# A change to a kernel

A Trainium2 kernel in raw Bass. Each change is traced through the code before it is run; then its result is given, and at the end why.

## The inputs

From the reference program:

~~~python
kernel_name = 'mk_adaln_d1_jaxref_r8_610ca8'
~~~

The reference program's inputs, by name, type and shape:

~~~text
L0_attn_hidden_states: float32 [1, 1024, 512]
L0_attn_scales_q: float32 [4, 4096]
L0_attn_scales_k: float32 [4, 1024]
L0_attn_scales_v: float32 [4, 1024]
L0_attn_scales_o: float32 [32, 512]
L0_attn_qw_q: int32 [512, 4096]
L0_attn_qw_k: int32 [512, 1024]
L0_attn_qw_v: int32 [512, 1024]
L0_attn_qw_o: int32 [4096, 512]
L0_ffn_W_gate: float16 [1792, 512]
L0_ffn_W_up: float16 [1792, 512]
L0_ffn_W_down: float16 [512, 1792]
L0_c: float32 [1, 512]
L0_wmod: float32 [512, 3072]
~~~

## The kernel

This version passes the check below. Parts that the changes do not touch are left out, as marked.

~~~python
from contextlib import ExitStack
from concourse import mybir
ALU = mybir.AluOpType
ACT = mybir.ActivationFunctionType
AX = mybir.AxisListType
F32 = mybir.dt.float32
F32R = mybir.dt.float32r
BF16 = mybir.dt.bfloat16
F16 = mybir.dt.float16
I32 = mybir.dt.int32
P = 128
S, H = 1024, 512
NH, NKV, HD = 32, 8, 128
HPG = NH // NKV
M = 1792
KT = H // P
ST = S // P
QB = 512
NB = S // QB
TPB = QB // P
UNITS = NB * HPG
TILES = UNITS * TPB
# ... lines 23 to 27 left out
MT = M // P
# ... lines 29 to 31 left out
class Allocator:
    def __init__(self, nc, ctx):
        self.nc, self.ctx = nc, ctx
    def sbuf(self, name, shape, dt=F32):
        return self.ctx.enter_context(self.nc.sbuf_tensor(name, shape, dt))
    def sbuf_shared(self, name, shape, shared_shape=None):
        with self.nc.sbuf_tensor(name + "_place", shared_shape or shape, F32) as place:
            pass
        return self.sbuf(name, shape, F32R), place
    def psum(self, name, shape, dt=F32):
        return self.ctx.enter_context(self.nc.psum_tensor(name, shape, dt))
    def sem(self, name):
        return self.ctx.enter_context(self.nc.semaphore(name))
NU, NT = NKV * UNITS, NKV * TILES
AHEAD_Q = 3
# ... lines 47 to 59 left out
def all_outs():
    outs = []
    for n in range(NT):
        g, at = n // TILES, (n // TPB % UNITS, n % TPB)
        if g and at in OUT_EARLY:
            outs.append((n, TPB + OUT_EARLY.index(at)))
        if at in OUT_LATE:
            outs.append((n, OUT_LATE.index(at)))
    return outs
OUTS = all_outs()
# ... lines 70 to 74 left out
TURNS = {use: k for k, use in enumerate(all_turns())}
# ... lines 76 to 85 left out
def jobs_at(g, u):
    return [(g + LATER[kind], kind, h) for kind, h in JOBS_AT.get(u, ()) if g + LATER[kind] < NKV]
# ... lines 88 to 107 left out
for _job in JOBS_LIST:
    if _job[1] == "O":
        FULL_RANK[_job] = len(FULL_RANK)
    else:
# ... lines 112 to 118 stand in the diff
    ctx = ExitStack()
    with ctx:
        al = Allocator(nc, ctx)
        sbuf, psum, sem = al.sbuf, al.psum, al.sem
        cosT, sinT = sbuf("cosT", [P, S]), sbuf("sinT", [P, S])
        v_hi, v_lo = sbuf("v_hi", [P, ST, HD], F32R), sbuf("v_lo", [P, ST, HD], F32R)
# ... lines 125 to 127 left out
        wo_hi = [sbuf(f"wo_hi{h}", [P, H], F32R) for h in range(HPG)]
        wo_lo = [sbuf(f"wo_lo{h}", [P, H], F32R) for h in range(HPG)]
        w_int, w_scale = sbuf("w_int", [P, 2, H], I32), sbuf("w_scale", [P, H])
        w_full = sbuf("w_full", [P, H])
        s_cols = sbuf("s_cols", [P, KT, NKV * JOBS])
        qT_hi, qT_lo = sbuf("qT_hi", [P, 2, QB], F32R), sbuf("qT_lo", [P, 2, QB], F32R)
        q_raw = sbuf("q_raw", [P, 2, QB])
        k_sined, roped = sbuf("k_sined", [P, QB]), sbuf("roped", [P, QB])
        cosed, sined = gates[:, 0, :], gates[:, 1, :]
        probs = sbuf("probs", [P, 2, S])
        k_raw, v_raw = sbuf("k_raw", [P, NB, QB]), sbuf("v_raw", [P, NB, QB])
        (ctx_hi, w_shift), (ctx_lo, w_scale1) = (al.sbuf_shared(n, [P, HPG, QB]) for n in ("ctx_hi", "ctx_lo"))
        ctx_full = sbuf("ctx_full", [P, 2, QB])
        r_spread = z2
# ... lines 142 to 147 stand in the diff
        TURN, CTX, PROJ = [ps[:, 4, :], ps[:, 5, :]], ps[:, 6, :], ps[:, 7, :]
        KV_BANK = [ps[:, 1, :], ps[:, 3, :]]
        START_BANK = [ps[:, 0, :], ps[:, 1, :], ps[:, 2, :], ps[:, 6, :]]
        xn, s_rows = acc, k_sined
        mod1_rows = probs[:, 1, :].rearrange("p (a n) -> p a n", n=H)
        ln_stats, ln_mv, ln_var, ln_std, ln_rstd, ln_fix = columns
# ... lines 154 to 162 left out
        LAST_OUT = [TURN[0], TURN[1], PROJ, CTX]
        c_loaded, consts_loaded, tables_loaded = sem("c_loaded"), sem("consts_loaded"), sem("tables_loaded")
        shift_loaded, scale_loaded, s_rows_loaded = sem("shift_loaded"), sem("scale_loaded"), sem("s_rows_loaded")
        x_loaded = [sem(f"x_loaded{b}") for b in range(NB)]
        silu_done, ones_ready, s_turned, s_copied = (
            sem(n) for n in ("silu_done", "ones_ready", "s_turned", "s_copied"))
        shift_sums, scale_sums, mod1_ready, mod1_copied = (
            sem(n) for n in ("shift_sums", "scale_sums", "mod1_ready", "mod1_copied"))
        n1_stats, n1_aggr, n1_var, n1_std, n1_rstd, n1_xn, n1_turned = (
            sem("n1_" + n) for n in ("stats", "aggr", "var", "std", "rstd", "xn", "turned"))
        n1_z, n1_hi, n1_lo_even, n1_lo_odd = (sem("n1_" + n) for n in ("z", "hi", "lo_even", "lo_odd"))
        pT_zeroed, acc_zeroed = sem("pT_zeroed"), sem("acc_zeroed")
        w_loaded = [sem("w_loaded0"), sem("w_loaded1")]
        w_scale_loaded = sem("w_scale_loaded")
        w_cast, w_dequant, w_hi_done, w_lo_done = (sem(n) for n in ("w_cast", "w_dequant", "w_hi_done", "w_lo_done"))
        kv_quarter, kv_first, kv_sums = sem("kv_quarter"), sem("kv_first"), sem("kv_sums")
        k_swapped, q_swapped = sem("k_swapped"), sem("q_swapped")
        k_cos, k_sin, k_roped, k_hi_done, k_lo_done = (
            sem(n) for n in ("k_cos", "k_sin", "k_roped", "k_hi_done", "k_lo_done"))
        v_turned, v_hi_done, v_lo_done = sem("v_turned"), sem("v_hi_done"), sem("v_lo_done")
        q_quarter, q_first, q_sums = sem("q_quarter"), sem("q_first"), sem("q_sums")
        q_cos, q_sin, q_roped, q_hi_done, q_lo_done = (
            sem(n) for n in ("q_cos", "q_sin", "q_roped", "q_hi_done", "q_lo_done"))
# ... lines 186 to 191 stand in the diff
        mod2_loaded = [sem(f"mod2_loaded{kt}") for kt in range(KT)]
        mod2_sums, mod2_rows, mod2_steps = sem("mod2_sums"), sem("mod2_rows"), sem("mod2_steps")
        x_first_loaded, gates_copied = sem("x_first_loaded"), sem("gates_copied")
        residual_scaled, residual_added = sem("residual_scaled"), sem("residual_added")
        n2_stats, n2_aggr, n2_var, n2_std, n2_rstd, n2_xn, n2_turned = (
            sem("n2_" + n) for n in ("stats", "aggr", "var", "std", "rstd", "xn", "turned"))
        n2_z, n2_hi, n2_lo_even, n2_lo_odd = (sem("n2_" + n) for n in ("z", "hi", "lo_even", "lo_odd"))
# ... lines 199 to 217 left out
        def turned_parts(n, j0, nj):
            at, t = j0 + TPB * (1 - n // (HPG * TPB) % 2), n % TPB
# ... lines 220 to 230 left out
            return KV_BANK[1] if n % TILES < TILES // 2 and n // TILES + 1 < NKV else PROJ
        def pv_parts(n):
            unit, t = n // TPB - 1, n % TPB
            if unit < 0:
# ... lines 235 to 241 stand in the diff
            else:
                eng.wait_ge(q_sums, w * (KT - 1) + kt)
        def wait_kv_part(eng, g, item, kt):
            number = g * 2 * NB + item
# ... lines 246 to 265 left out
        def outs_upto(n):
            return sum(1 for k, _ in OUTS if k <= n)
        def split_slots(n):
            g, u, t, unit = place(n)
            at = {(3, 2): 0, (3, 3): 1, (4, 1): 2, (5, 1): 3, (7, 2): 4, (7, 3): 5}.get((u, t))
            if at is not None:
                return [g * UNITS + at]
            if g and (u, t) == (0, 1):
                return [g * UNITS - 2]
            if g and (u, t) == (1, 1):
                return [g * UNITS - 1]
            return []
# ... lines 278 to 288 left out
        def _(sp):
            def load_job(number):
# ... lines 291 to 294 left out
                sp.dma_start(w_int[:, slot, :], wjobs[g, JOB_ROW[kind] + h]).then_inc(w_loaded[slot], 16)
                if kind == "O":
                    if FULL_RANK[JOBS_LIST[number]]:
                        sp.wait_ge(w_dequant, FULL_RANK[JOBS_LIST[number]])
                    sp.dma_start(w_scale[:, :], sjobs[g, JWO + h].partition_broadcast(P)).then_inc(w_scale_loaded, 16)
            def wait_used(number):
                job = JOBS_LIST[number]
                if job[1] == "O":
                    sp.wait_ge(w_dequant, FULL_RANK[job] + 1)
                else:
                    sp.wait_ge(w_cast, CAST_RANK[job] + 1)
            def swap_halves(out, src, done):
                sp.dma_start(out[0:64, :], src[64:128, :]).then_inc(done, 16)
                sp.dma_start(out[64:128, :], src[0:64, :]).then_inc(done, 16)
            def k_swap(g, half):
                i = g * NB + half
                sp.wait_ge(kv_sums, (g * 2 * NB + half + 1) * (KT - 1))
                if i:
                    sp.wait_ge(k_roped, i)
                swap_halves(k_sined, k_raw[:, half, :], k_swapped)
            def q_swap(w):
                sp.wait_ge(q_sums, (w + 1) * (KT - 1))
                if w:
                    sp.wait_ge(q_roped, w)
                swap_halves(sined, q_raw[:, w % 2, :], q_swapped)
            def load_x(b, loaded):
                sp.dma_start(x[:, b * TPB:(b + 1) * TPB, :],
                             x_dram[b * QB:(b + 1) * QB, :].rearrange("(t p) n -> p t n", p=P)).then_inc(loaded[b], 16)
            def load_mod2(j, kt):
                col = MOD2[j][0]
                sp.dma_start(mod2_places[kt], wmod_dram[kt * P:(kt + 1) * P, col * H:(col + 1) * H])\
                    .then_inc(mod2_loaded[kt], 16)
            sp.dma_start(c_col[:, :], c_dram).then_inc(c_loaded, 16)
            for j, (w, loaded) in enumerate(((w_shift, shift_loaded), (w_scale1, scale_loaded))):
                sp.dma_start(w[:, :, :], wmod_dram[:, j * H:(j + 1) * H].rearrange("(t p) n -> p t n", p=P))\
                    .then_inc(loaded, 16)
            load_x(0, x_loaded)
            sp.dma_start(ident[:, :], ident_dram).then_inc(consts_loaded, 16)
            sp.dma_start(masks[:, :, :], masks_dram).then_inc(consts_loaded, 16)
            sp.dma_start(s_rows[0:NKV * JOBS, :], sjobs.rearrange("g k n -> (g k) n")).then_inc(s_rows_loaded, 16)
# ... lines 335 to 337 left out
            sp.dma_start(cosT[:, :], cos_dram).then_inc(tables_loaded, 16)
            sp.dma_start(sinT[:, :], sin_dram).then_inc(tables_loaded, 16)
# ... lines 340 to 348 left out
            q_swap(1)
            load_job(8)
            load_job(9)
            for n in range(NT):
# ... lines 353 to 360 stand in the diff
                            sp.wait_ge(mod2_sums, (j - 1) * KT + kt + 1)
                        elif kt == 0:
                            sp.wait_ge(scores_ready, TILES * (NKV - 1))
                        load_mod2(j, kt)
                for number in LOAD_AT.get(n, ()):
                    load_job(number)
                if n == NT - 2 * TPB:
                    sp.wait_ge(mod2_steps, 13)
                    sp.wait_ge(q_quarter, NU * KT)
                    for i in range(TPB):
                        sp.dma_start(x_first[i][:, :], x_dram[i * P:(i + 1) * P, :]).then_inc(x_first_loaded, 16)
            sp.wait_ge(side_done, 2 * NU)
            load_x(1, x_again)
            for s in range(2):
                sp.dma_start(raw[:, s, :], ffn_dram[s]).then_inc(raw_loaded[s], 16)
        @block.gpsimd
        def _(pool):
# ... lines 378 to 398 left out
            def k_sin_part(g, half):
                i = g * NB + half
                pool.wait_ge(k_swapped, 32 * (i + 1))
                pool.tensor_tensor(k_sined[:, :], k_sined[:, :], sinT[:, half_columns(half)], ALU.mult).then_inc(k_sin, 1)
# ... lines 403 to 407 left out
            def q_sin_part(w):
                pool.wait_ge(q_swapped, 32 * (w + 1))
                pool.tensor_tensor(sined, sined, sinT[:, q_columns(w)], ALU.mult).then_inc(q_sin, 1)
# ... lines 411 to 413 left out
                if w:
                    pool.wait_ge(q_lo_done, w)
                pool.tensor_tensor(roped[:, :], cosed, sined, ALU.add).then_inc(q_roped, 1)
            def q_lo_part(w):
# ... lines 418 to 423 stand in the diff
                                   ALU.subtract).then_inc(ctx_lo_done, 1)
            def residual(i):
                pool.wait_ge(out_added, len(OUTS) - TPB + i + 1)
                pool.tensor_tensor(acc[:, i, :], acc[:, i, :], gate_a, ALU.mult).then_inc(residual_scaled, 1)
# ... lines 428 to 452 left out
            q_sin_part(1)
            q_add(1)
            pool.memset(acc[:, :, :], 0.0).then_inc(acc_zeroed, 1)
            cast(JOBS_LIST[6])
# ... lines 457 to 472 stand in the diff
                elif job:
                    cast(job)
                if g == NKV - 1:
                    if (u, t) == (7, 0):
# ... lines 477 to 480 left out
                    if (u, t) == (7, 2):
                        residual(2)
                    if (u, t) == (7, 3):
                        residual(3)
# ... lines 485 to 490 stand in the diff
        @block.scalar
        def _(act):
            def wo_hi_part(job):
                g, _, h = job
                act.wait_ge(w_dequant, FULL_RANK[job] + 1)
                if g:
                    act.wait_ge(out_ready, outs_upto(g * TILES + 3 * TPB + 1))
                act.copy(wo_hi[h][:, :], w_full[:, :]).then_inc(w_hi_done, 1)
# ... lines 499 to 509 left out
            def q_hi(w):
                act.wait_ge(q_roped, w + 1)
                act.copy(qT_hi[:, w % 2, :], roped[:, :]).then_inc(q_hi_done, 1)
            def k_hi(g, half):
                act.wait_ge(k_roped, g * NB + half + 1)
                act.copy(kT_hi[:, half_of_keys(g, half)], k_raw[:, half, :]).then_inc(k_hi_done, 1)
            def v_hi_part(g, half):
                act.wait_ge(v_turned, g * NB + half + 1)
                act.copy(v_hi[:, half * TPB:(half + 1) * TPB, :].rearrange("p t d -> p (t d)"),
                         KV_BANK[1]).then_inc(v_hi_done, 1)
            def turn(n):
                unit, t = n // TPB, n % TPB
                if unit:
                    act.wait_ge(side_done, 2 * unit - 1 + t // 2)
                for c, (j0, nj) in enumerate(chunks_of(n)):
                    act.wait_ge(turn_ready, CHUNKS_UPTO[n] + c + 1)
                    act.copy(turned_parts(n, j0, nj)[0], chunk_view(n, c, nj)).then_inc(turn_hi, 1)
            def exponential(n):
                unit, t = n // TPB, n % TPB
# ... lines 529 to 538 stand in the diff
                if unit % HPG == 0 and unit:
                    g, u = unit // UNITS, unit % UNITS
                    act.wait_ge(out_ready, outs_upto(g * TILES + (u + 3) * TPB + 2))
                act.copy(ctx_hi[:, unit % HPG, :], ctx_full[:, unit % 2, :]).then_inc(ctx_hi_done, 1)
            def root(b):
# ... lines 544 to 546 left out
            def first_piece_hi(n):
                kt, c = piece_at(n)
                act.wait_ge(n1_z, n + 1)
                act.copy(hT_hi[:, kt, c], START_Z[n % KT]).then_inc(n1_hi, 1)
# ... lines 551 to 555 left out
            for kt in range(KT):
                turned = START_BANK[3][:, kt * rows:(kt + 1) * rows].rearrange("p (g k) -> p g k", k=JOBS)
                columns_out = s_cols[:, kt, :].rearrange("p (g k) -> p g k", k=JOBS)
                act.copy(columns_out[:, :, 0:JWQ], turned[:, :, 0:JWQ])
# ... lines 560 to 579 left out
            kv_first_part(0, 3, START_BANK[0])
            k_hi(0, 1)
            for n in range(NT):
                g, u, t, unit = place(n)
                if n >= 2:
# ... lines 585 to 592 stand in the diff
                        kv_first_part((n - 1) // TILES + 1, q // KT, KV_BANK[0])
                if t == 0 and unit + 1 < NU:
                    q_hi(unit + 1)
                if t == 1 and unit + AHEAD_Q < NU:
                    q_first_part(unit + AHEAD_Q, PROJ)
                if (u, t) == (3, 1) and g + 1 < NKV:
                    k_hi(g + 1, 0)
                if (u, t) == (0, 1) and g:
# ... lines 601 to 606 stand in the diff
            turn(NT - 2)
            ctx_hi_part(NU - 2)
            act.wait_ge(n2_var, 1)
            act.activation(ln_std[:, 0:TPB], ln_var[:, 0:TPB], ACT.Sqrt).then_inc(n2_std, 1)
            turn(NT - 1)
            r_copy(NU - 1)
            ctx_hi_part(NU - 1)
            for n in range(KT):
                act.wait_ge(n2_z, n + 1)
                act.copy(hT_hi[:, n, 0:QB], PIECE_Z[n]).then_inc(n2_hi, 1)
        @block.vector
        def _(dve):
            def dequant(job):
# ... lines 620 to 625 left out
                dve.scalar_tensor_tensor(out=w_full[:, :], in0=w_int[:, slot, :], scalar=-ZERO,
                                         in1=w_scale[:, :], op0=ALU.add, op1=ALU.mult).then_inc(w_dequant, 1)
            def q_sum(w, kt, bank):
                dve.wait_ge(q_quarter, w * KT + kt + 1)
                wait_q_part(dve, w, kt - 1)
                dve.scalar_tensor_tensor(out=q_raw[:, w % 2, :], in0=bank, scalar=q_scale(w, kt), in1=q_raw[:, w % 2, :],
                                         op0=ALU.mult, op1=ALU.add).then_inc(q_sums, 1)
            def kv_sum(g, item, kt, bank):
                dve.wait_ge(kv_quarter, (g * 2 * NB + item) * KT + kt + 1)
                wait_kv_part(dve, g, item, kt - 1)
                dve.scalar_tensor_tensor(out=kv_raw(item), in0=bank, scalar=kv_scale(g, item, kt), in1=kv_raw(item),
                                         op0=ALU.mult, op1=ALU.add).then_inc(kv_sums, 1)
            def q_cos_part(w):
                dve.wait_ge(q_sums, (w + 1) * (KT - 1))
                if w:
                    dve.wait_ge(q_roped, w)
                dve.tensor_tensor(cosed, q_raw[:, w % 2, :], cosT[:, q_columns(w)], ALU.mult).then_inc(q_cos, 1)
            def k_cos_part(g, half):
                dve.wait_ge(k_swapped, 32 * (g * NB + half + 1))
                dve.tensor_tensor(k_raw[:, half, :], k_raw[:, half, :], cosT[:, half_columns(half)],
                                  ALU.mult).then_inc(k_cos, 1)
# ... lines 647 to 656 left out
            def turn(n):
                for c, (j0, nj) in enumerate(chunks_of(n)):
                    hi, lo = turned_parts(n, j0, nj)
                    dve.wait_ge(turn_hi, CHUNKS_UPTO[n] + c + 1)
                    dve.tensor_tensor(lo, chunk_view(n, c, nj), f32(hi), ALU.subtract).then_inc(turn_lo, 1)
            def minimum(n):
                dve.wait_ge(scores_ready, n + 1)
                view = scores_view(n)
                dve.tensor_reduce(neg_max[:, n % 2:n % 2 + 1], view, AX.XY if len(view.shape) == 3 else AX.X,
# ... lines 666 to 679 stand in the diff
                if number == 0:
                    dve.wait_ge(acc_zeroed, 1)
                dve.tensor_tensor(acc[:, tile, :], src, acc[:, tile, :], ALU.add).then_inc(out_added, 1)
            def weigh(rows, kt, total, sums, count):
                if kt == 0:
                    dve.tensor_scalar(total, rows, c_silu[:, kt:kt + 1], None, ALU.mult).then_inc(sums, 1)
                else:
                    dve.wait_ge(sums, count)
                    dve.scalar_tensor_tensor(out=total, in0=rows, scalar=c_silu[:, kt:kt + 1], in1=total,
                                             op0=ALU.mult, op1=ALU.add).then_inc(sums, 1)
# ... lines 690 to 694 left out
            def gate_parts(j):
# ... lines 696 to 700 left out
                dve.tensor_scalar(work_a[:, :], rows, 0.0, 2.0, ALU.is_ge, ALU.mult).then_inc(mod2_steps, 1)
                dve.tensor_scalar(work_b[:, :], rows, -1.0, None, ALU.mult).then_inc(mod2_steps, 1)
            def gate_value(j):
# ... lines 704 to 708 left out
                dve.scalar_tensor_tensor(out=(gate_a, gate_b)[j], in0=work_a[:, :], scalar=-1.0, in1=work_b[:, :],
                                         op0=ALU.add, op1=ALU.mult).then_inc(mod2_steps, 1)
            def column_parts():
                every = ident[:, :].unsqueeze(1).to_broadcast([P, KT, P])
                for j, work in enumerate((work_a, work_b)):
# ... lines 714 to 716 left out
                    dve.tensor_tensor(work[:, :].rearrange("p (t n) -> p t n", n=P),
                                      MOD2_ROWS[j].rearrange("p (t n) -> p t n", n=P), every,
                                      ALU.mult).then_inc(mod2_steps, 1)
            def column_values():
                dve.wait_ge(mod2_steps, 10)
                dve.tensor_reduce(mod_cols[:, 2 * KT:3 * KT], work_a[:, :].rearrange("p (t n) -> p t n", n=P), AX.X,
# ... lines 723 to 726 left out
                dve.tensor_scalar(mod_cols[:, 3 * KT:4 * KT], mod_sum[:, :], 1.0, None, ALU.add).then_inc(mod2_steps, 1)
# ... lines 728 to 730 left out
            def mod2_work(u, t):
                if u < 2:
                    mod2_sum(u, t)
                elif u == 2:
                    for kt in {1: (0, 1), 2: (2,), 3: (3,)}.get(t, ()):
                        mod2_sum(2, kt)
                elif u == 3 and t < 2:
# ... lines 738 to 741 left out
                elif (u, t) == (3, 1):
                    gate_value(0)
                    gate_parts(1)
                elif (u, t) == (3, 2):
                    gate_value(1)
                elif (u, t) == (3, 3):
                    column_parts()
                elif (u, t) == (4, 0):
                    column_values()
                elif (u, t) == (7, 2):
                    second_stats(0)
                    second_stats(1)
                elif (u, t) == (7, 3):
                    second_stats(2)
            def tokens_first():
# ... lines 757 to 761 left out
                dve.tensor_tensor(fix, rstd, rstd, ALU.mult).then_inc(n2_rstd, 1)
                dve.wait_ge(n2_rstd, 2)
                dve.tensor_tensor(fix, fix, var, ALU.mult).then_inc(n2_rstd, 1)
                dve.wait_ge(n2_rstd, 3)
                dve.tensor_scalar(fix, fix, -0.5, 1.5, ALU.mult, ALU.add).then_inc(n2_rstd, 1)
                dve.wait_ge(n2_rstd, 4)
                dve.tensor_tensor(rstd, rstd, fix, ALU.mult).then_inc(n2_rstd, 1)
                dve.wait_ge(n2_rstd, 5)
                for i in range(TPB):
                    dve.tensor_scalar(xn_first[i], acc[:, i, :], ln_mv[:, i, 0:1], ln_rstd[:, i:i + 1],
                                      ALU.subtract, ALU.mult).then_inc(n2_xn, 1)
            def piece_z(n):
                dve.wait_ge(n2_turned, n + 1)
                dve.tensor_scalar(PIECE_Z[n], ps[:, n, :], mod_cols[:, 3 * KT + n:3 * KT + n + 1],
                                  mod_cols[:, 2 * KT + n:2 * KT + n + 1], ALU.mult, ALU.add).then_inc(n2_z, 1)
# ... lines 777 to 786 left out
            def tokens(b):
# ... lines 788 to 792 left out
                dve.tensor_tensor(fix, rstd, rstd, ALU.mult).then_inc(n1_rstd, 1)
                dve.wait_ge(n1_rstd, step + 2)
                dve.tensor_tensor(fix, fix, var, ALU.mult).then_inc(n1_rstd, 1)
                dve.wait_ge(n1_rstd, step + 3)
                dve.tensor_scalar(fix, fix, -0.5, 1.5, ALU.mult, ALU.add).then_inc(n1_rstd, 1)
                dve.wait_ge(n1_rstd, step + 4)
                dve.tensor_tensor(rstd, rstd, fix, ALU.mult).then_inc(n1_rstd, 1)
                dve.wait_ge(n1_rstd, step + 5)
                for i in range(b * TPB, (b + 1) * TPB):
                    dve.tensor_scalar(xn[:, i, :], x[:, i, :], ln_mv[:, i, 0:1], ln_rstd[:, i:i + 1],
                                      ALU.subtract, ALU.mult).then_inc(n1_xn, 1)
            def first_piece_z(n):
# ... lines 805 to 811 left out
                dve.tensor_scalar(START_Z[kt], PIECES[kt], mod1[:, KT + kt:KT + kt + 1], mod1[:, kt:kt + 1],
                                  ALU.mult, ALU.add).then_inc(n1_z, 1)
# ... lines 814 to 858 left out
            outs = {n: (number, tile) for number, (n, tile) in enumerate(OUTS)}
            for n in range(NT):
                g, u, t, unit = place(n)
                minimum(n)
                w, kt = (n - 1) // TPB + AHEAD_Q, (n - 1) % TPB
                summed = n and kt and w < NU
                late_out = n - 1 in outs and out_bank(n - 1) is PROJ
# ... lines 866 to 873 left out
                for q in kv_quarters(n - 1) if n else []:
                    if q % KT:
                        kv_sum((n - 1) // TILES + 1, q // KT, q % KT, KV_BANK[q % 2])
                if n - 1 in outs:
# ... lines 878 to 885 stand in the diff
                    k_cos_part(g + 1, u - 1)
                if (u, t) == (3, 2) and g + 1 < NKV:
                    k_lo_part(g + 1, 0)
                if (u, t) == (0, 2) and g:
# ... lines 890 to 895 left out
            recip(NU - 1)
# ... lines 897 to 905 left out
            ctx_scale(NU - 1)
            piece_z(0)
            dve.wait_ge(ctx_hi_done, NU)
            dve.wait_ge(ctx_lo_done, NU - 1)
            dve.tensor_tensor(ctx_lo[:, HPG - 1, :], ctx_full[:, 1, :], f32(ctx_hi[:, HPG - 1, :]),
                              ALU.subtract).then_inc(ctx_lo_done, 1)
# ... lines 912 to 916 left out
            for i in range(TPB):
                out_add(len(OUTS) + i, TPB + i, LAST_OUT[i])
        @block.tensor
        def _(pe):
# ... lines 921 to 924 left out
            def scores(n):
# ... lines 926 to 940 left out
                for k, (c0, c1) in enumerate(chunks):
# ... lines 942 to 948 left out
            def turn(n):
                pe.wait_ge(probs_ready, n + 1)
                for c, (j0, nj) in enumerate(chunks_of(n)):
                    wait_turn_bank(pe, n, c)
                    bank = turn_bank(n, c)
                    for j in range(nj):
                        mm = pe.transpose(bank[:, j * P:(j + 1) * P], probs[:, n % 2, (j0 + j) * P:(j0 + j + 1) * P],
# ... lines 956 to 969 stand in the diff
                mm.then_inc(r_turned, 1)
            def turn_values(g, half):
                item = g * 2 * NB + NB + half
                pe.wait_ge(kv_sums, (item + 1) * (KT - 1))
                if g + 1 < NKV:
                    wait_kv_part(pe, g + 1, half, 3 - 2 * half)
                elif half:
# ... lines 977 to 979 left out
                mm.then_inc(v_turned, 1)
            def times_v(unit, side, j0, j1):
                g, b = unit // UNITS, unit % UNITS // HPG
                pe.wait_ge(turn_lo, CHUNKS_UPTO[unit * TPB + 2 * side + 2])
# ... lines 984 to 990 stand in the diff
                    at = j + TPB * (1 - b)
                    pe.matmul(CTX[:, c], v_hi[:, j, :], pT_hi[:, at, c], start=(j == 0), stop=False)
                    pe.matmul(CTX[:, c], v_hi[:, j, :], pT_lo[:, at, c], start=False, stop=False)
                    mm = pe.matmul(CTX[:, c], v_lo[:, j, :], pT_hi[:, at, c], start=False, stop=(j == tiles - 1))
                if j1 == tiles:
                    mm.then_inc(side_done, 1)
            def kv_quarter_part(g, q):
# ... lines 998 to 1000 left out
                elif q in (5, 7):
                    pe.wait_ge(v_lo_done, (g - 1) * NB + (q - 3) // 2)
                elif q in (9, 11, 13, 15) and g > 1:
                    pe.wait_ge(out_added, outs_upto((g - 1) * TILES + q - 2))
                else:
                    wait_kv_part(pe, g, (q - 2) // KT, (q - 2) % KT)
                wait_weight(pe, (g, "KV"[item // NB], 0))
                quarter(KV_BANK[q % 2], (wk, wv)[item // NB], item % NB, kt, kv_quarter)
            def q_quarter_part(n):
# ... lines 1010 to 1017 stand in the diff
                    wait_q_part(pe, (n - 1) // TPB + AHEAD_Q, (n - 1) % TPB)
                wait_weight(pe, (w // UNITS, "Q", w % HPG))
                quarter(PROJ, wq[w % HPG], w % UNITS // HPG, t, q_quarter)
            def project_out(i, out):
# ... lines 1022 to 1067 left out
            for k, (kind, number) in enumerate(start):
# ... lines 1069 to 1087 left out
            outs = dict(OUTS)
# ... lines 1089 to 1091 left out
            for n in range(NT):
                g, u, t, unit = place(n)
                if n + 1 < NT:
                    scores(n + 1)
                w = unit + AHEAD_Q
                late_out = n in outs and out_bank(n) is PROJ
                if w < NU and late_out:
# ... lines 1099 to 1107 stand in the diff
                for q in kv_quarters(n):
                    kv_quarter_part(g + 1, q)
                if (u, t) in ((0, 3), (1, 1)):
                    turn_values(g, u)
                if n in outs:
                    if not late_out:
                        wait_kv_part(pe, g + 1, n % TILES // KT, n % TILES % KT)
                    elif w < NU:
                        wait_q_part(pe, w, t)
# ... lines 1117 to 1123 stand in the diff
                            wait_weight(pe, (g, "O", HPG - 1))
                    project_out(outs[n], out_bank(n))
                if g == NKV - 1 and (u, t) in ((2, 2), (3, 2)):
                    for j in range(2):
# ... lines 1128 to 1130 left out
                        pe.matmul(MOD2_ROWS[j], ones[:, 0:1].to_broadcast([P, P]), MOD2[2 * (u - 2) + j][1],
                                  start=True, stop=True).then_inc(mod2_rows, 1)
            turn(NT - 1)
            turn_recips(NU - 1)
            times_v(NU - 1, 0, 0, 6)
            times_v(NU - 1, 1, 0, 8)
            pe.wait_ge(n2_xn, TPB)
            for n in range(KT):
                for i in range(TPB):
# ... lines 1140 to 1146 stand in the diff
                project_out(TPB + i, LAST_OUT[i])
STEPS = NB * MT
TURN_AFTER = (9, 10)
def slot_uses():
# ... lines 1151 to 1157 left out
def ffn_phase(nc, hT_hi, hT_lo, x, x_in, xn, z, columns, mod_cols, gates, ident, raw, loaded, x_again, ffn_dram, out_dram):
    ctx = ExitStack()
    with ctx:
        al = Allocator(nc, ctx)
        sbuf, psum, sem = al.sbuf, al.psum, (lambda n: al.sem("ffn_" + n))
        w_gu = [sbuf(f"ffn_w_gu{s}", [P, 2 * KT, P], F32R) for s in range(2)]
        w_down = [sbuf(f"ffn_w_down{s}", [P, H], F32R) for s in range(2)]
        gated, mid = sbuf("ffn_gated", [P, 2, QB]), sbuf("ffn_mid", [P, 2, QB])
        mid_hi = [sbuf(f"ffn_mid_hi{s}", [P, QB], F32R) for s in range(2)]
        mid_lo = [sbuf(f"ffn_mid_lo{s}", [P, QB], F32R) for s in range(2)]
        fin = sbuf("ffn_fin", [P, TPB, H])
        ps = psum("ffn_ps", [P, 8, 512])
        gu_cast, down_cast, gate_up, silued, product, hi_done, lo_done, down = (
            sem(n) for n in ("gu_cast", "down_cast", "gate_up", "silued", "product", "hi_done", "lo_done", "down"))
        scaled, pool_added, dve_added, stored = sem("scaled"), sem("pool_added"), sem("dve_added"), sem("stored")
        last_down = sem("last_down")
        residual_scaled, residual_added = sem("residual_scaled"), sem("residual_added")
        n2_stats, n2_aggr, n2_var, n2_std, n2_rstd, n2_xn, n2_turned, n2_z, n2_hi, n2_lo = (
            sem("n2_" + n) for n in ("stats", "aggr", "var", "std", "rstd", "xn", "turned", "z", "hi", "lo"))
        ln_stats, ln_mv, ln_var, ln_std, ln_rstd, ln_fix = columns
        half, tiles, cols = slice(TPB, ST), range(TPB, ST), slice(QB, S)
# ... lines 1179 to 1186 left out
        def _(sp):
            for m in range(2, STEPS):
                sp.wait_ge(down_cast, m - 1)
                sp.dma_start(raw[:, m % 2, :], ffn_dram[m % MT]).then_inc(loaded[m % 2], 16)
            for i in range(ST):
                if i in DVE_ADDS:
                    sp.wait_ge(dve_added, DVE_ADDS.index(i) + 1)
                else:
                    sp.wait_ge(pool_added, i + 1)
                sp.dma_start(out_dram[i * P:(i + 1) * P, :], x[:, i, :]).then_inc(stored, 16)
            sp.wait_ge(stored, 16 * ST)
        @block.gpsimd
        def _(pool):
            for k, i in enumerate(tiles):
                pool.tensor_tensor(x[:, i, :], x[:, i, :], gates[:, 0, :], ALU.mult).then_inc(residual_scaled, 1)
                pool.wait_ge(residual_scaled, k + 1)
                if k == 0:
                    pool.wait_ge(x_again[1], 16)
# ... lines 1205 to 1214 left out
        def _(act):
            for m in range(STEPS):
# ... lines 1217 to 1220 left out
                act.copy(mid_hi[s][:, :], mid[:, s, :]).then_inc(hi_done, 1)
# ... lines 1222 to 1224 left out
                if m in TURN_AFTER:
                    for k in range(2):
# ... lines 1227 to 1230 left out
                        act.activation(z[:, n % 2, :], piece(n), ACT.Identity, bias=mod_cols[:, 2 * KT + n:2 * KT + n + 1],
                                       scale=mod_cols[:, 3 * KT + n:3 * KT + n + 1]).then_inc(n2_z, 1)
                        act.wait_ge(n2_z, n + 1)
                        act.copy(hT_hi[:, n, cols], z[:, n % 2, :]).then_inc(n2_hi, 1)
        @block.vector
        def _(dve):
            def cast_gu(m):
                dve.wait_ge(loaded[m % 2], (m // 2 + 1) * 16)
                dve.tensor_copy(w_gu[m % 2][:, :, :].rearrange("p a n -> p (a n)"),
                                raw[:, m % 2, 0:2 * H]).then_inc(gu_cast, 1)
            def cast_down(m):
                dve.tensor_copy(w_down[m % 2][:, :], raw[:, m % 2, 2 * H:3 * H]).then_inc(down_cast, 1)
            def second_norm(m):
# ... lines 1244 to 1247 left out
                if m == TPB + 1:
                    for k, i in enumerate(tiles):
# ... lines 1250 to 1253 left out
                if m == 7:
# ... lines 1255 to 1258 left out
                    dve.tensor_tensor(fix, rstd, rstd, ALU.mult).then_inc(n2_rstd, 1)
                    dve.wait_ge(n2_rstd, 2)
                    dve.tensor_tensor(fix, fix, var, ALU.mult).then_inc(n2_rstd, 1)
                    dve.wait_ge(n2_rstd, 3)
                    dve.tensor_scalar(fix, fix, -0.5, 1.5, ALU.mult, ALU.add).then_inc(n2_rstd, 1)
                    dve.wait_ge(n2_rstd, 4)
                    dve.tensor_tensor(rstd, rstd, fix, ALU.mult).then_inc(n2_rstd, 1)
                if m in (7, 8):
                    dve.wait_ge(n2_rstd, 5)
                    for i in (TPB + 2 * (m - 7), TPB + 2 * (m - 7) + 1):
                        dve.tensor_scalar(xn[:, i, :], x[:, i, :], ln_mv[:, i, 0:1], ln_rstd[:, i:i + 1],
                                          ALU.subtract, ALU.mult).then_inc(n2_xn, 1)
# ... lines 1271 to 1273 left out
            for m in range(STEPS):
                b, s, slot = m // MT, m % 2, slot_of("step", m)
                dve.wait_ge(silued, m + 1)
                dve.tensor_tensor(mid[:, s, :], gated[:, s, :], ps[:, 2 * slot + 1, :], ALU.mult).then_inc(product, 1)
# ... lines 1278 to 1287 left out
                if m == MT - 1:
                    dve.wait_ge(down, MT)
                    for t in range(TPB):
                        dve.tensor_tensor(fin[:, t, :], ps[:, 4 + t, :], gates[:, 1, :], ALU.mult).then_inc(scaled, 1)
            dve.wait_ge(pool_added, TPB)
            for t in range(TPB):
                dve.wait_ge(last_down, t + 1)
                dve.tensor_tensor(fin[:, t, :], ps[:, 4 + t, :], gates[:, 1, :], ALU.mult).then_inc(scaled, 1)
# ... lines 1296 to 1299 left out
        def _(pe):
# ... lines 1301 to 1322 left out
            def project_down(m):
                s, first, last = m % 2, m % MT == 0, m % MT == MT - 1
# ... lines 1325 to 1327 left out
                for t in range(TPB):
                    q = slice(t * P, (t + 1) * P)
                    pe.matmul(ps[:, 4 + t, :], mid_hi[s][:, q], w_down[s][:, :], start=first, stop=False)
# ... lines 1331 to 1335 left out
            def turn(p):
# ... lines 1337 to 1339 left out
                for n in (2 * p, 2 * p + 1):
                    for k, i in enumerate(tiles):
# ... lines 1342 to 1353 left out
def build(nc, x, wmod, c, wjobs, sjobs, ffn, cos, sin, ident_dram, masks_dram, r_scratch, out):
    ctx = ExitStack()
    with ctx:
        al = Allocator(nc, ctx)
        hT_hi, hT_lo = al.sbuf("hT_hi", [P, KT, S], F32R), al.sbuf("hT_lo", [P, KT, S], F32R)
        acc = al.sbuf("acc", [P, ST, H])
        ident = al.sbuf("ident", [P, P])
        masks = al.sbuf("masks", [P, 2, P], BF16)
        mod_cols = al.sbuf("mod_cols", [P, 4 * KT])
        gates, z2 = al.sbuf("gates", [P, 2, H]), al.sbuf("z2", [P, 2, QB])
        (pT_hi, x_place), (pT_lo, xn2) = al.sbuf_shared("pT_hi", [P, ST, QB]), al.sbuf_shared("pT_lo", [P, ST, QB])
        with nc.sbuf_tensor("raw", [P, 2, 3 * H], F16) as raw:
            pass
        kT_parts = [al.sbuf_shared(n, [P, 3 * QB]) for n in ("kT_hi", "kT_lo")]
        columns = [al.sbuf("ln_" + n, [P, ST, k] if k else [P, ST])
                   for n, k in (("stats", 6), ("mv", 2), ("var", 0), ("std", 0), ("rstd", 0), ("fix", 0))]
# ... lines 1370 to 1376 stand in the diff
           L0_attn_qw_q, L0_attn_qw_k, L0_attn_qw_v, L0_attn_qw_o, L0_ffn_W_gate, L0_ffn_W_up, L0_ffn_W_down,
           L0_c, L0_wmod):
    import numpy as np
    import concourse.bacc as bacc
# ... lines 1381 to 1390 left out
    wjobs = jobs(by_head(array(L0_attn_qw_k), NKV), by_head(array(L0_attn_qw_v), NKV),
                 by_head(array(L0_attn_qw_q), NH), array(L0_attn_qw_o).reshape(NH, HD, H))
    sjobs = jobs(scale_by_head(array(L0_attn_scales_k), NKV), scale_by_head(array(L0_attn_scales_v), NKV),
# ... lines 1394 to 1396 left out
    ffn = np.ascontiguousarray(np.concatenate(
# ... lines 1398 to 1401 left out
    cos = np.ascontiguousarray(np.concatenate([np.cos(angle), np.cos(angle)], axis=1).T.astype(np.float32))
    sin = np.ascontiguousarray(np.concatenate([-np.sin(angle), np.sin(angle)], axis=1).T.astype(np.float32))
# ... lines 1404 to 1407 left out
    arrays = {"x": array(L0_attn_hidden_states)[0], "wmod": array(L0_wmod),
              "c": np.ascontiguousarray(array(L0_c).reshape(KT, P).T), "wjobs": wjobs, "sjobs": sjobs,
              "ffn": ffn, "cos": cos, "sin": sin, "ident": np.eye(P, dtype=np.float32), "masks": masks}
# ... lines 1411 to 1413 left out
    r_scratch = nc.dram_tensor("r_scratch", (2, QB), F32, kind="Internal").ap()
    out = nc.dram_tensor("out", (S, H), F32, kind="ExternalOutput").ap()
    build(nc, aps["x"], aps["wmod"], aps["c"], aps["wjobs"], aps["sjobs"], aps["ffn"], aps["cos"], aps["sin"],
          aps["ident"], aps["masks"], r_scratch, out)
    r = run_bass_kernel_spmd(nc, [{"in_" + n: a for n, a in arrays.items()}], core_ids=[0])
    return r.results[0]["out"].reshape(1, S, H)
~~~

## The check

Each version is built for the chip and then run in the instruction-level simulator with its race detector on. The run must end, and the outputs must be finite and agree with the reference within bounds. A version can fail by a data race, a semaphore race, a deadlock, NaN or inf, wrong values, a read of memory that it has not written, or a refusal by the build. The simulator fills memory that was never written with NaN and refuses most reads of bytes that still belong to an earlier tile. The race detector takes semaphore waits and drains, with what follows from them, as order. Queue order serves between TensorE's matmuls and transposes, except in the row-tile case below; on another engine it does not order a compute instruction's write after an earlier compute instruction's read, whatever the distance. It also counts as data races, when nothing orders them, two engines on one PSUM bank and 32-partition quadrant, reads included; two matmuls from different row tiles of one tiling mode into one bank and quadrant; and two Pool instructions in which different Q7 cores both read or both write the same 16 partitions, the cores being counted from each operand's start partition. A wait on an engine's compute instruction covers its earlier compute instructions. Most reads of SBUF or PSUM bytes last written under another tensor's name are refused, padding included.

## Change 1, to the kernel above

~~~diff
--- before.py
+++ after.py
@@ -112,7 +112,7 @@
         CAST_RANK[_job] = len(CAST_RANK)
 JOB_ROW = {"K": JWK, "V": JWV, "Q": JWQ, "O": JWO}
 def attention_phase(nc, hT_hi, hT_lo, acc, ident, masks, kT_parts, pT_hi, pT_lo, x, z2, gates, mod_cols, raw,
-                    columns, x_again, raw_loaded, ffn_dram, x_dram, wmod_dram, c_dram,
+                    columns, x_again, raw_loaded, r_scratch, ffn_dram, x_dram, wmod_dram, c_dram,
                     wjobs, sjobs, cos_dram, sin_dram, ident_dram, masks_dram):
     (kT_hi, kT_hi_place), (kT_lo, kT_lo_place) = kT_parts
     identb, maskb = masks[:, 0, :], masks[:, 1, :]
@@ -142,6 +142,7 @@
         neg_max = sbuf("neg_max", [P, 2])
         mod_sum = sbuf("mod_sum", [P, KT])
         row_sum, row_recip = sbuf("row_sum", [P, 2, TPB]), sbuf("row_recip", [P, 2, TPB])
+        recip_blocks = sbuf("recip_blocks", [P, TPB, 32])
         c_col, c_silu, ones = sbuf("c_col", [P, KT]), sbuf("c_silu", [P, KT]), sbuf("ones", [P, 1])
         mod1 = sbuf("mod1", [P, 2 * KT])
         ps = psum("ps", [P, 8, 512])
@@ -186,6 +187,8 @@
         scores_ready, min_ready, probs_ready = sem("scores_ready"), sem("min_ready"), sem("probs_ready")
         turn_ready, turn_hi, turn_lo = sem("turn_ready"), sem("turn_hi"), sem("turn_lo")
         recip_ready, r_turned, r_copied = sem("recip_ready"), sem("r_turned"), sem("r_copied")
+        blocks_turned, r_stored, ctx_copied = (sem(n) for n in ("blocks_turned", "r_stored", "ctx_copied"))
+        r_loaded = [sem("r_loaded0"), sem("r_loaded1")]
         side_done, ctx_scaled, ctx_hi_done, ctx_lo_done = (
             sem(n) for n in ("side_done", "ctx_scaled", "ctx_hi_done", "ctx_lo_done"))
         out_ready, out_added = sem("out_ready"), sem("out_added")
@@ -235,7 +238,7 @@
                 return []
             half = TPB if unit % UNITS >= HPG else 2
             first = 0 if unit % UNITS else 1
-            return {first: [(0, 0, 2 * half - 2)], 2: [(1, 0, half), (1, half, 2 * half)]}.get(t, [])
+            return {first: [(0, 0, 2 * half - 2)], 2: [(1, 0, 2 * half)]}.get(t, [])
         def wait_q_part(eng, w, kt):
             if kt == 0:
                 eng.wait_ge(q_first, w + 1)
@@ -353,8 +356,18 @@
                 g, u, t, unit = place(n)
                 if t == 0 and u in (1, 2) and g + 1 < NKV:
                     k_swap(g + 1, u - 1)
+                if t == 1 and unit:
+                    sp.wait_ge(blocks_turned, unit)
+                    sp.dma_start(r_scratch[(unit - 1) % 2].rearrange("(t a q) -> a t q", t=TPB, q=32),
+                                 recip_blocks[0:P:32, :, :]).then_inc(r_stored, 16)
                 if t == 1 and unit + 2 < NU:
                     q_swap(unit + 2)
+                if t == 2 and unit:
+                    sp.wait_ge(r_stored, 16 * unit)
+                    if unit >= 3:
+                        sp.wait_ge(ctx_scaled, unit - 2)
+                    sp.dma_start(r_spread[:, (unit - 1) % 2, :], r_scratch[(unit - 1) % 2].partition_broadcast(P))\
+                        .then_inc(r_loaded[(unit - 1) % 2], 16)
                 if g == NKV - 1:
                     for j, kt in MOD2_LOADS.get(n % TILES, ()):
                         if j:
@@ -418,6 +431,11 @@
                 pool.wait_ge(q_hi_done, w + 1)
                 pool.tensor_tensor(qT_lo[:, w % 2, :], roped[:, :], f32(qT_hi[:, w % 2, :]),
                                    ALU.subtract).then_inc(q_lo_done, 1)
+            def ctx_scale(unit):
+                pool.wait_ge(ctx_copied, unit + 1)
+                pool.wait_ge(r_loaded[unit % 2], 16 * (unit // 2 + 1))
+                pool.tensor_tensor(ctx_full[:, unit % 2, :], ctx_full[:, unit % 2, :], r_spread[:, unit % 2, :],
+                                   ALU.mult).then_inc(ctx_scaled, 1)
             def ctx_lo_part(unit):
                 pool.wait_ge(ctx_hi_done, unit + 1)
                 pool.tensor_tensor(ctx_lo[:, unit % HPG, :], ctx_full[:, unit % 2, :], f32(ctx_hi[:, unit % HPG, :]),
@@ -457,16 +475,22 @@
             cast(JOBS_LIST[7])
             for n in range(NT):
                 g, u, t, unit = place(n)
+                if t == 0 and unit >= 2:
+                    ctx_scale(unit - 2)
                 if t == 1 and unit + 1 < NU:
                     q_lo_part(unit + 1)
+                if t == 2:
+                    for w in split_slots(n):
+                        ctx_lo_part(w)
                 if t == 2 and unit + 2 < NU:
                     q_sin_part(unit + 2)
                     q_add(unit + 2)
                 if t == 1 and u in (1, 2) and g + 1 < NKV:
                     k_sin_part(g + 1, u - 1)
                     k_add(g + 1, u - 1)
-                for w in split_slots(n):
-                    ctx_lo_part(w)
+                if t != 2:
+                    for w in split_slots(n):
+                        ctx_lo_part(w)
                 job = job_at(n)
                 if job and job[1] == "O":
                     wo_lo_part(job)
@@ -485,6 +509,7 @@
                         pool.wait_ge(q_roped, NU)
                         for j, gate in enumerate((gate_a, gate_b)):
                             pool.tensor_copy(gates[:, j, :], gate).then_inc(gates_copied, 1)
+            ctx_scale(NU - 2)
             ctx_lo_part(NU - 2)
             piece_lo(pool, 0, n2_lo_even)
             piece_lo(pool, 2, n2_lo_even)
@@ -529,10 +554,14 @@
                 act.wait_ge(min_ready, n + 1)
                 act.activation(probs_view(n), scores_view(n), ACT.Exp, bias=neg_max[:, n % 2:n % 2 + 1], scale=-1.0,
                                accum_out=row_sum[:, unit % 2, t:t + 1]).then_inc(probs_ready, 1)
+            def ctx_copy(unit):
+                act.wait_ge(side_done, 2 * (unit + 1))
+                if unit >= 2:
+                    act.wait_ge(ctx_lo_done, unit - 1)
+                act.copy(ctx_full[:, unit % 2, :], CTX).then_inc(ctx_copied, 1)
             def r_copy(unit):
-                act.wait_ge(r_turned, unit + 1)
-                if unit >= 2:
-                    act.wait_ge(ctx_scaled, unit - 1)
+                act.wait_ge(r_turned, 1)
+                act.wait_ge(ctx_scaled, unit - 1)
                 act.copy(r_spread[:, unit % 2, :], PROJ).then_inc(r_copied, 1)
             def ctx_hi_part(unit):
                 act.wait_ge(ctx_scaled, unit + 1)
@@ -585,8 +614,6 @@
                     turn(n - 2)
                 if (u, t) in ((1, 0), (1, 2)):
                     v_hi_part(g, t // 2)
-                if t == 3 and unit:
-                    r_copy(unit - 1)
                 exponential(n)
                 for q in kv_quarters(n - 1) if n else []:
                     if q % KT == 0:
@@ -601,6 +628,8 @@
                     k_hi(g, 1)
                 for w in split_slots(n):
                     ctx_hi_part(w)
+                if t == 3 and unit:
+                    ctx_copy(unit - 1)
                 job = job_at(n)
                 if job and job[1] == "O":
                     wo_hi_part(job)
@@ -666,14 +695,17 @@
                                   ALU.min).then_inc(min_ready, 1)
             def recip(unit):
                 dve.wait_ge(probs_ready, (unit + 1) * TPB)
-                if unit >= 2:
-                    dve.wait_ge(r_turned, unit - 1)
                 dve.reciprocal(row_recip[:, unit % 2, :], row_sum[:, unit % 2, :]).then_inc(recip_ready, 1)
+            def recip_turn(unit):
+                if unit:
+                    dve.wait_ge(r_stored, 16 * unit)
+                dve.wait_ge(recip_ready, unit + 1)
+                dve.transpose(recip_blocks[:, :, :].rearrange("p t q -> p (t q)"),
+                              row_recip[:, unit % 2, :].unsqueeze(2).to_broadcast([P, TPB, 32])).then_inc(blocks_turned, 1)
             def ctx_scale(unit):
                 dve.wait_ge(side_done, 2 * (unit + 1))
-                dve.wait_ge(r_copied, unit + 1)
-                if unit >= 2:
-                    dve.wait_ge(ctx_lo_done, unit - 1)
+                dve.wait_ge(r_copied, 1)
+                dve.wait_ge(ctx_lo_done, unit - 1)
                 dve.tensor_tensor(ctx_full[:, unit % 2, :], CTX, r_spread[:, unit % 2, :], ALU.mult).then_inc(ctx_scaled, 1)
             def out_add(number, tile, src):
                 dve.wait_ge(out_ready, number + 1)
@@ -878,8 +910,7 @@
                     out_add(*outs[n - 1], out_bank(n - 1))
                 if t == 0 and unit:
                     recip(unit - 1)
-                if t == 3 and unit:
-                    ctx_scale(unit - 1)
+                    recip_turn(unit - 1)
                 if t == 1 and unit + 2 < NU:
                     q_cos_part(unit + 2)
                 if t == 1 and u in (1, 2) and g + 1 < NKV:
@@ -956,14 +987,9 @@
                                           ident[:, :])
                     mm.then_inc(turn_ready, 1)
             def turn_recips(unit):
-                n, w = (unit + 1) * TPB + 2, unit + 1 + AHEAD_Q
                 pe.wait_ge(recip_ready, unit + 1)
-                if w < NU and n - 1 not in outs:
-                    wait_q_part(pe, w, 1)
-                else:
-                    pe.wait_ge(out_added, outs_upto(n - 1))
-                    pe.wait_ge(q_sums, min(NU * (KT - 1), w * (KT - 1) + 1))
-                    pe.wait_ge(r_copied, unit)
+                pe.wait_ge(out_added, len(OUTS))
+                pe.wait_ge(q_sums, NU * (KT - 1))
                 for t in range(TPB):
                     mm = pe.transpose(PROJ[:, t * P:(t + 1) * P], row_recip[:, unit % 2, t:t + 1].to_broadcast([P, P]),
                                       ident[:, :])
@@ -984,7 +1010,7 @@
                 if unit % HPG == 0:
                     pe.wait_ge(v_lo_done, g * NB + b + 1)
                 if side == 0 and j0 == 0 and unit:
-                    pe.wait_ge(ctx_scaled, unit)
+                    pe.wait_ge(ctx_copied, unit)
                 c = slice(side * 2 * P, (side + 1) * 2 * P)
                 tiles = b * TPB + 2 * side + 2
                 for j in range(j0, j1):
@@ -1010,8 +1036,6 @@
                 w, t = n // TPB + AHEAD_Q, n % TPB
                 if n == 0:
                     pe.wait_ge(n1_z, NB * KT)
-                elif t == 2 and n > TPB:
-                    pe.wait_ge(r_copied, n // TPB)
                 elif n - 1 in outs and out_bank(n - 1) is PROJ:
                     pe.wait_ge(out_added, outs_upto(n - 1))
                 else:
@@ -1099,9 +1123,7 @@
                     q_quarter_part(n)
                 if n:
                     turn(n - 1)
-                for k, (side, j0, j1) in enumerate(pv_parts(n)):
-                    if k:
-                        turn_recips(unit - 1)
+                for side, j0, j1 in pv_parts(n):
                     times_v(unit - 1, side, j0, j1)
                 if w < NU and not late_out:
                     q_quarter_part(n)
@@ -1117,7 +1139,6 @@
                     else:
                         pe.wait_ge(q_sums, NU * (KT - 1))
                         pe.wait_ge(out_added, outs_upto(n - 1))
-                        pe.wait_ge(r_copied, unit if t > 2 else unit - 1)
                     if outs[n] % TPB == 0:
                         pe.wait_ge(ctx_lo_done, unit // HPG * HPG)
                         if outs[n] == 0:
@@ -1140,7 +1161,7 @@
                     mm = pe.transpose(ps[:, n, i * P:(i + 1) * P], xn_first[i][:, n * P:(n + 1) * P], ident[:, :])
                 mm.then_inc(n2_turned, 1)
             pe.wait_ge(turn_lo, CHUNKS_UPTO[NT])
-            pe.wait_ge(r_copied, NU)
+            pe.wait_ge(r_copied, 1)
             pe.wait_ge(out_added, len(OUTS))
             pe.wait_ge(ctx_lo_done, NU)
             for i in range(TPB):
@@ -1370,7 +1391,7 @@
         x_again = [al.sem(f"x_again{b}") for b in range(NB)]
         raw_loaded = [al.sem("raw_loaded0"), al.sem("raw_loaded1")]
         attention_phase(nc, hT_hi, hT_lo, acc, ident, masks, kT_parts, pT_hi, pT_lo, x_place, z2, gates,
-                        mod_cols, raw, columns, x_again, raw_loaded, ffn, x, wmod, c, wjobs, sjobs, cos, sin, ident_dram, masks_dram)
+                        mod_cols, raw, columns, x_again, raw_loaded, r_scratch, ffn, x, wmod, c, wjobs, sjobs, cos, sin, ident_dram, masks_dram)
         ffn_phase(nc, hT_hi, hT_lo, acc, x_place, xn2, z2, columns, mod_cols, gates, ident, raw, raw_loaded, x_again, ffn,
                   out)
 def kernel(L0_attn_hidden_states, L0_attn_scales_q, L0_attn_scales_k, L0_attn_scales_v, L0_attn_scales_o,
~~~

### Trace

1. The hunks in order.
 - `attention_phase` and its call in `build` gain `r_scratch`, DRAM (2, 512) F32.
 - New SBUF `recip_blocks` [128,4,32].
 - New semaphores `blocks_turned`, `r_stored`, `ctx_copied`, `r_loaded[2]`.
 - `pv_parts`: the second side becomes one part.
 - SP: at t=1 a store of reciprocals to `r_scratch`; at t=2 a broadcast load into `r_spread` (z2).
 - Pool: a new `ctx_scale`, called at t=0, and `ctx_lo_part` moved earlier at t=2; one more `ctx_scale(NU - 2)` after the loop.
 - Scalar: a new `ctx_copy` (CTX, bank 6, into `ctx_full`); `r_copy` is left for the last unit only.
 - Vector: `recip` loses its `r_turned` wait; `recip_turn` is new; `ctx_scale` is kept for the last unit.
 - TensorE: `turn_recips` runs only at the end; `times_v` waits on `ctx_copied`; the `r_copied` waits on PROJ (bank 7) go, except the last one, which is now for 1.

2. Layout. `dve.transpose` reads `row_recip[:, unit % 2, :]` broadcast to [128,4,32] and writes 128 fp32 columns. The Trainium skill says that the VectorE transpose works on independent 32×32 blocks (VectorE page). So in block (a, t), every output row holds `row_recip[32a+q, t]` at column q. The store takes partitions 0, 32, 64 and 96 as [4,4,32] to index t·128 + 32a + q, which is token t·128 + partition. The old PROJ transpose gave the same order. Operands are fp32 in SBUF on both sides with 128 elements each; the output is viewed flat, the input 3-D. The skill does not state a builder rule on that shape pair. The strided partitions sit in dim 0 of a DMA, where the partition belongs. `recip_blocks` costs 512 bytes per partition, small growth, and the total cannot be formed from the printed lines.

3. Does `recip_turn` overwrite `recip_blocks` under a store? `recip_turn(v)` waits `r_stored >= 16*v`. Stores 0..v-1 add exactly 16·v, and store v-1 is issued at SP tile (v, t=1) after `blocks_turned >= v`. v=0: no wait, no earlier store. v=1: 16. v=62: 992. Only one store is ever in flight, so partial completions of two stores cannot mix. Closed.

4. `recip` lost its wait; is `row_recip` overwritten while being read? `recip(v)` writes slot v%2, last read by `recip_turn(v-2)`. Before it, `recip_turn(v-1)` waited `r_stored >= 16*(v-1)`; store v-2 was issued only after `blocks_turned >= v-1`, the completion of `recip_turn(v-2)`. The read is ordered by semaphores, not by queue position. The `recip` result is read after `recip_ready >= v+1`.

5. DRAM reuse. Store v at SP (v+1, t=1) overwrites scratch slot v%2, which load v-2 read. SP itself waits only `blocks_turned >= v+1` there. Is load v-2 known to be complete? `recip_turn(v)` on VectorE follows `minimum` at tile (v+1, 0), which waits `scores_ready`. Those scores consume `qT_lo` of unit v+1, made by pool `q_lo_part(v+1)` at pool tile (v, t=1). Pool ran `ctx_scale(v-2)` at (v, t=0), which waited on that load's `r_loaded`. The wait inside `scores` is left out, but it has to cover `qT_lo` in the passing kernel. Since a wait on an engine's compute instruction covers its earlier compute instructions and the waits it had passed before, the chain orders load v-2 before store v. The load itself follows `r_stored >= 16*unit`, so it reads landed data.

6. `r_spread` reuse. Load v (unit=v+1) waits `ctx_scaled >= unit-2 = v-1`, i.e. `ctx_scale(v-2)`, the former reader of slot v%2. v=2: waits for 1. v=62: waits for 61. `r_loaded[v%2]` is awaited at 16·(v//2+1): v=0 gives 16, v=1 gives 16 on the other semaphore, v=62 gives 512 after 32 even loads. Loads v and v+2 are never in flight together.

7. `ctx_full`. `ctx_copy(v)` at Scalar (v+1, t=3) waits `side_done >= 2(v+1)` and `ctx_lo_done >= v-1`, the last reader of the slot. By `split_slots`: v=2 at (3,3) needs lo(0), placed at (3,2); v=4 at (5,3) needs lo(2), at (4,1); v=6 at (7,3) needs lo(4), at (7,2); v=8 at (1,3) of the next group needs lo(6), at (0,1). All precede. Then the pool scales at (v+2, 0), while hi parts come at (3,2) for 0, (3,3) for 1, (4,1) for 2, (5,1) for 3, (0,1) for 6 and (1,1) for 7: never before the scale.

8. Can the new cross waits form a cycle? Pool at (u,0) waits for Scalar (u-1,3). Scalar there needs scores and minima of that tile, whose `qT_lo` was made a unit earlier, and lo parts placed earlier. PE `times_v(u-1)` at (u,0) or (u,1) waits `ctx_copied >= u-1`, made at Scalar (u-1,3), which needs only PE work through that earlier tile. SP (u,1) waits for VectorE (u,0), the same distance as its existing `q_swap(u+2)` wait. At (3,2) pool runs ctx_lo before `q_add`; Scalar's hi waits `out_ready` up to PE tile (3,2), and nothing printed there needs that `q_add`. `LOAD_AT` and `MOD2_LOADS` are left out, so their positions cannot be traced.

9. CTX bank. PE's next start on side 0 waits `ctx_copied >= unit`; Scalar reads only after both sides. Bank 6 thus has PE and Scalar ordered both ways. The merged second part keeps start at j=0 and stop at the last j.

10. PROJ bank after the removed `r_copied` waits. The t=2 quarter now falls to either `out_added` for a PROJ out at n-1 or `wait_q_part` for n-1, the real last reader. In-loop reciprocals no longer use the bank. The final `turn_recips(NU - 1)` waits `out_added >= len(OUTS)` and all `q_sums`. Closed.

11. `ctx_scaled` is incremented by Pool (0..62) and once by VectorE (63). Can VectorE's increment meet the wait for 63? VectorE waits `r_copied >= 1`; Scalar's `r_copy` is issued after `ctx_hi_part(NU - 2)`, which waits `ctx_scaled >= 63`. Hence Pool's last increment comes first and the value goes 63, then 64. `r_copy` itself waits for 62 and writes slot 1, last read by `ctx_scale(61)`; the final `ctx_full` slot 1 waits `ctx_lo_done >= 62`, so lo(61) is done.

12. No fault was met. The riskiest access is the store into `r_scratch` over a slot still being loaded; it is closed by pool's `q_lo_part` following `ctx_scale` and by the scores wait behind `minimum(n)`. What remains is the builder's view of the transpose operands and the unprinted load positions. The forecast is a pass.

Verdict before the run: it passes the check (chance of passing: 80 in 100).

### Result

The version passed the check. It also gave the right result on a Trainium2 chip.

## Why change 1 passed

A near version failed with a semaphore race:

~~~text
SemaphoreRace: SP (I-121) increments semaphore 172:r_loaded from 16 to 32 and is not ordered after Pool (I-1035)'s wait for it >= 16, which can be met by SP (I-109) (incremented it to 16) and also by this update: on hardware the wait may pass after either.
~~~

From that version to this one:

~~~diff
--- before.py
+++ after.py
@@ -188,6 +188,6 @@
         turn_ready, turn_hi, turn_lo = sem("turn_ready"), sem("turn_hi"), sem("turn_lo")
         recip_ready, r_turned, r_copied = sem("recip_ready"), sem("r_turned"), sem("r_copied")
-        blocks_turned, r_stored, r_loaded, ctx_copied = (
-            sem(n) for n in ("blocks_turned", "r_stored", "r_loaded", "ctx_copied"))
+        blocks_turned, r_stored, ctx_copied = (sem(n) for n in ("blocks_turned", "r_stored", "ctx_copied"))
+        r_loaded = [sem("r_loaded0"), sem("r_loaded1")]
         side_done, ctx_scaled, ctx_hi_done, ctx_lo_done = (
             sem(n) for n in ("side_done", "ctx_scaled", "ctx_hi_done", "ctx_lo_done"))
@@ -368,5 +368,5 @@
                         sp.wait_ge(ctx_scaled, unit - 2)
                     sp.dma_start(r_spread[:, (unit - 1) % 2, :], r_scratch[(unit - 1) % 2].partition_broadcast(P))\
-                        .then_inc(r_loaded, 16)
+                        .then_inc(r_loaded[(unit - 1) % 2], 16)
                 if g == NKV - 1:
                     for j, kt in MOD2_LOADS.get(n % TILES, ()):
@@ -434,5 +434,5 @@
             def ctx_scale(unit):
                 pool.wait_ge(ctx_copied, unit + 1)
-                pool.wait_ge(r_loaded, 16 * (unit + 1))
+                pool.wait_ge(r_loaded[unit % 2], 16 * (unit // 2 + 1))
                 pool.tensor_tensor(ctx_full[:, unit % 2, :], ctx_full[:, unit % 2, :], r_spread[:, unit % 2, :],
                                    ALU.mult).then_inc(ctx_scaled, 1)
~~~

The place most likely to break was the count on the broadcast loads. SP issues load v when its `unit` is v+1, and `sp.wait_ge(ctx_scaled, unit - 2)` applies only from `unit >= 3`. So loads 0 and 1 are issued without any wait on Pool's use of load 0, and the printed chains reaching SP there (`blocks_turned`, `q_swap`, `k_swap`) end in Pool work placed before `ctx_scale(0)`.

The near version put every load on one `r_loaded`, and Pool waited `16 * (unit + 1)`. Its message shows SP I-121 raising the semaphore from 16 to 32 while Pool I-1035's wait for 16 can be met by I-109 or by I-121; likely these are loads 0 and 1 and `ctx_scale(0)`.

Here `r_loaded[(unit - 1) % 2]` gives loads 0 and 1 different semaphores. The next load on the same one is v+2, issued at `unit` = v+3 after `ctx_scaled >= v+1`. That count means `ctx_scale(v)` has finished, and its `r_loaded[unit % 2]` wait came before it. Each wait for `16 * (unit // 2 + 1)` can therefore be met by one load only.

The deciding rule, that an increment which could also meet a wait must be ordered after that wait or after the increments the wait counted, fits the message. The Trainium skill's DMA page gives the hardware side: one semaphore per in-flight slot.

The trace in hindsight. The forecast was right. Step 6 decided it: `Loads v and v+2 are never in flight together`, recounted as `ctx_scaled >= v+1` before load v+2, and 512 on the even semaphore after 32 loads for v=62. Step 12 ranked the `r_scratch` store as riskiest, while the near version's run shows that the loads' semaphore needed the split.

Step 5 rested on the left-out wait inside `scores`, and step 8 on the left-out `LOAD_AT` and `MOD2_LOADS`. The pass shows no race reported on the scratch slot, no deadlock, and a build that accepts the transpose operands left open in step 2. The right result on a Trainium2 chip was reported separately.

To carry over. When DMA loads into two alternating slots are counted by semaphore, check that the next load on the same semaphore is issued only after the consumer's previous wait has passed or after the loads which that wait counts have completed; here a guard two loads back orders that only with one semaphore per slot.
